# A change to a kernel

A Trainium2 kernel in Tile. Each change is traced through the code before it is run; then its result is given, and at the end why.

## The inputs

The reference program's inputs, by name, type and shape:

~~~text
x: float32 [8, 256, 256]
ctx_1024: float32 [8, 120, 256]
L0_ffn_w1_w: float32 [1024, 256]
L0_ffn_w1_s: float32 [1024]
L0_ffn_w2_w: float32 [1024, 256]
L0_ffn_w2_s: float32 [1024]
L0_ffn_h1_w: float32 [1024, 1024]
L0_ffn_h1_s: float32 [1024]
L0_ffn_h2_w: float32 [1024, 1024]
L0_ffn_h2_s: float32 [1024]
L0_ffn_w3_w: float32 [256, 1024]
L0_ffn_w3_s: float32 [256]
~~~

## The kernel

This version passes the check below.

~~~python
from contextlib import ExitStack
import concourse.bass as bass
import concourse.tile as tile
from concourse import mybir
from concourse._compat import with_exitstack
from concourse.masks import make_identity
F32 = mybir.dt.float32
F32R = mybir.dt.float32r
BF16 = mybir.dt.bfloat16
I32 = mybir.dt.int32
AF = mybir.ActivationFunctionType
ALU = mybir.AluOpType
AX = mybir.AxisListType
PSUM = bass.MemoryType.PSUM
DRAM = bass.MemoryType.DRAM
P = 128
NB = 8
S = 256
D = 256
L = 120
NT = 4
N = 2 * S
EPS = 1e-5
GELU_C = 0.044715
GELU_S = 0.7978845608028654
NCH = 22
RING = 4
FORCE_GENERAL = False
WEIGHT = {1: "11", 2: "12", 3: "s4", 4: "22", 5: "s1", 6: "s2", 7: "21"}
GROUP = {2: "a", 1: "b", 6: "b", 7: "b", 4: "b", 5: "c", 3: "c"}
BANKS = {"a": (0, 1), "c": (2, 3), "b": (4, 5)}
OPENS, CLOSES = (1, 5, 2), (2, 3, 4)
ORDER = (1, 5, 2, 6, 3, 7, 4)
ORDER_FIRST = (1, 2, 5, 6, 3, 7, 4)
ORDER_NEXT = (1, 5, 6, 3, 7, 2, 4)
class Plan:
    def __init__(self):
        self.ops, self.writer, self.readers, self.last = [], {}, {}, {}
    def add(self, engine, weight, emit, r=(), w=(), lag=0.2, early=0.0, chain=None):
        i, deps = len(self.ops), {}
        for k in r:
            if k in self.writer:
                deps[self.writer[k]] = True
            self.readers.setdefault(k, []).append(i)
        for k in w:
            if k in self.writer:
                deps[self.writer[k]] = True
            for j in self.readers.pop(k, ()):
                if j != i:
                    deps[j] = True
            self.writer[k] = i
        if chain is not None:
            if chain in self.last:
                deps.setdefault(self.last[chain], False)
            self.last[chain] = i
        self.ops.append((engine, weight, emit, deps, lag, early))
    def dma(self, engine, weight, emit, mb, r=(), w=(), chain=None):
        n = ("dma", len(self.ops))
        self.add(engine, weight, emit, r=r, w=list(w) + [n], chain=chain)
        self.add("DMA", mb / 0.4, lambda: None, r=list(r) + [n], w=w, lag=2.0,
                 chain=chain and chain + " landed")
    def issue(self, reorder=True):
        ops, n = self.ops, len(self.ops)
        if not reorder:
            for op in ops:
                op[2]()
            return
        users = [[] for _ in range(n)]
        for i, op in enumerate(ops):
            for d, waits in op[3].items():
                users[d].append((i, waits))
        rank = [0.0] * n
        for i in reversed(range(n)):
            tail = max((rank[u] + (ops[i][4] if waits else 0) for u, waits in users[i]), default=0)
            rank[i] = tail + ops[i][1] + ops[i][5]
        missing = [len(op[3]) for op in ops]
        ready = [0.0] * n
        free, avail, order = {}, {}, []
        for i in range(n):
            avail.setdefault(ops[i][0], [])
            free.setdefault(ops[i][0], 0.0)
            if not missing[i]:
                avail[ops[i][0]].append(i)
        while len(order) < n:
            at, engine = min(
                (max(free[e], min(ready[i] for i in c)), e) for e, c in avail.items() if c
            )
            i = max((j for j in avail[engine] if ready[j] <= at), key=lambda j: (rank[j], -j))
            avail[engine].remove(i)
            order.append((at, i))
            free[engine] = end = at + ops[i][1]
            for u, waits in users[i]:
                ready[u] = max(ready[u], end + (ops[i][4] if waits else 0))
                missing[u] -= 1
                if not missing[u]:
                    avail[ops[u][0]].append(u)
        self.order = order
        for _, i in order:
            ops[i][2]()
act = lambda n, ptr=0: 0.17 + 0.09 * ptr + n / 1200
dve = lambda n: 0.16 + n / 960
PE = 0.119
@with_exitstack
def xattn_ffn_kernel(ctx: ExitStack, tc: tile.TileContext, x, ctx_b, wall, scal, s3, out):
    nc = tc.nc
    const = ctx.enter_context(tc.tile_pool(name="const", bufs=1))
    ident = const.tile([P, P], F32, name="ident")
    eps_exp = const.tile([P, 2], F32, name="eps_exp")
    ones = const.tile([P, 1], F32, name="ones")
    sc = const.tile([P, 32], F32, name="sc")
    sc_half = const.tile([P, 8], F32, name="sc_half")
    sc_glu = const.tile([P, 8], F32, name="sc_glu")
    s3b = const.tile([P, D], F32, name="s3b")
    bad = const.tile([P, 1024], BF16, name="bad")
    flag = const.tile([1, 1], I32, name="flag")
    class Attention:
        def __init__(self, pool, n):
            new = lambda name, shape: [pool.tile(shape, F32, name=f"{name}{i}") for i in range(n)]
            self.xb, self.cb = new("xb", [P, 2, D]), new("cb", [P, 2 * L + D])
            self.xn, self.xnT = new("xn", [P, 2, D]), new("xnT", [P, 2, S])
            self.e, self.q = new("ge", [L, S]), new("gq", [L, S])
            self.st, self.mv = new("ln_st", [P, 2, 6]), new("ln_mv", [P, 2, 2])
            self.ve, self.rs = new("ln_ve", [P, 2]), new("ln_rs", [P, 2])
        def load(self, plan, b, i, pieces):
            xv = x[b * S : (b + 1) * S, :].rearrange("(j p) d -> p j d", p=P)
            def load_x(js):
                nc.sync.dma_start(self.xb[i][:, js, :], xv[:, js, :])
            for js in pieces:
                plan.dma("SP", 0.45, lambda js=js: load_x(js), 0.128 * (js.stop - js.start),
                         w=[("xb", i, j) for j in range(js.start, js.stop)])
            plan.dma("SP", 0.45, lambda: nc.sync.dma_start(self.cb[i], ctx_b[b]), 0.25,
                     w=[("cb", i)])
        def run(self, plan, i, js, bank, bank_key, x1, x1_key, finish, early):
            blocks = range(js.start, js.stop)
            nj = len(blocks)
            n = nj * P
            cols = slice(js.start * P, js.stop * P)
            keys = lambda name: [(name, i, j) for j in blocks]
            xb, xn = self.xb[i][:, js, :], self.xn[i][:, js, :]
            cT = self.cb[i][:, : 2 * L].rearrange("p (k l) -> p k l", k=2)
            cN = self.cb[i][:L, 2 * L :]
            xnT, e, q = self.xnT[i][:, :, cols], self.e[i][:, cols], self.q[i][:, cols]
            st, mv = self.st[i][:, js, :], self.mv[i][:, js, :]
            ve, rs = self.ve[i][:, js], self.rs[i][:, js]
            halves = bank[:, : 2 * n].rearrange("p (k c) -> p k c", k=2)
            g = bank[:L, :n]
            y = bank[:, : nj * D].rearrange("p (j d) -> p j d", d=D)
            add = plan.add
            def layernorm(src, src_keys, name):
                def stats():
                    for j in range(nj):
                        nc.vector.bn_stats(st[:, j, :], src[:, j, :])
                def aggregate():
                    for j in range(nj):
                        nc.vector.bn_aggr(mv[:, j, :], st[:, j, :])
                    nc.vector.tensor_scalar_add(ve, mv[:, :, 1], EPS)
                def root():
                    nc.gpsimd.tensor_tensor(rs, ve, eps_exp[:, :nj], op=ALU.pow)
                def norm():
                    for j in range(nj):
                        nc.vector.tensor_scalar(
                            xn[:, j, :], src[:, j, :], mv[:, j, 0:1], rs[:, j : j + 1],
                            op0=ALU.subtract, op1=ALU.mult)
                add("DVE", 0.42 * nj, stats, src_keys, keys("st"))
                add("DVE", 0.17 * nj + 0.15, aggregate, keys("st"), keys("mv"))
                add("POOL", 0.45 + 0.3 * nj, root, keys("mv"), keys("rs") + keys(name))
                add("DVE", 0.42 * nj, norm, src_keys + keys("mv") + keys("rs"), keys("xn"))
            def transposes():
                for j in range(nj):
                    for k in range(2):
                        nc.tensor.transpose(
                            halves[:, k, j * P : (j + 1) * P], xn[:, j, k * P : (k + 1) * P], ident)
            def scores():
                for k in range(2):
                    nc.tensor.matmul(g, lhsT=cT[:, k, :], rhs=xnT[:, k, :],
                                     start=(k == 0), stop=(k == 1))
            def values():
                for j in range(nj):
                    nc.tensor.matmul(y[:, j, :], lhsT=e[:, j * P : (j + 1) * P], rhs=cN,
                                     start=True, stop=True)
            layernorm(xb, keys("xb"), "first")
            add("PE", 0.22 * nj, transposes, keys("xn"), [bank_key])
            add("ACT", act(2 * n), lambda: nc.scalar.copy(xnT, halves), [bank_key], keys("xnT"))
            add("PE", 0.43 * nj, scores, keys("xnT") + [("cb", i)], [bank_key])
            add("ACT", act(n), lambda: nc.scalar.activation(e, g, AF.Square), [bank_key], keys("e"))
            add("DVE", dve(n), lambda: nc.vector.scalar_tensor_tensor(
                q, e, 1.0 / GELU_C, g, op0=ALU.add, op1=ALU.mult), [bank_key] + keys("e"), keys("q"))
            add("ACT", act(n), lambda: nc.scalar.activation(q, q, AF.Tanh, scale=GELU_S * GELU_C),
                [], keys("q"))
            add("DVE", dve(n), lambda: nc.vector.scalar_tensor_tensor(
                e, q, 1.0, e, op0=ALU.add, op1=ALU.mult), keys("q"), keys("e"))
            add("PE", 0.43 * nj, values, keys("e") + [("cb", i)], [bank_key])
            add("DVE", dve(2 * n), lambda: nc.vector.scalar_tensor_tensor(
                x1, y, 0.5, xb, op0=ALU.mult, op1=ALU.add), [bank_key] + keys("xb"), x1_key)
            layernorm(x1, x1_key, "second")
            add("PE", 0.22 * nj, transposes, keys("xn"), [bank_key])
            finish(halves, bank_key, n, early)
    def finish_rows(o, po, x1):
        nc.vector.tensor_mul(o, po, s3b)
        nc.vector.tensor_add(o, o, x1)
    with ExitStack() as es, ExitStack() as wide:
        open_pool = lambda stack, name, **kw: stack.enter_context(
            tc.tile_pool(name=name, bufs=1, **kw))
        keep = open_pool(es, "keep")
        psum = open_pool(es, "psum", space=PSUM)
        dram = open_pool(es, "spill", space=DRAM)
        es.enter_context(tc.manual_schedule())
        mm = [psum.tile([P, N], F32, name=f"mm{i}") for i in range(6)]
        pa = [psum.tile([P, N], F32, name=f"pa{i}") for i in range(2)]
        hi = [keep.tile([P, 4, S], F32R, name=f"hi{i}") for i in range(RING)]
        lo = [keep.tile([P, 4, S], F32R, name=f"lo{i}") for i in range(RING)]
        half = {n: keep.tile([P, 4, N], F32, name=n) for n in ("hb0", "hb1", "hc0", "hc1")}
        p1 = keep.tile([P, 4, S], F32, name="p1")
        u2 = keep.tile([P, 4, S], F32, name="u2")
        p5 = keep.tile([P, 4, S], F32, name="p5")
        x1 = keep.tile([P, 2 * NB, D], F32, name="x1")
        spill = dram.tile([NT, 2, P, 4 * N], F32, name="spill")
        first = es.enter_context(ExitStack())
        h1p = open_pool(first, "h1p")
        h1 = {n: h1p.tile([P, 4, 4, P], F32R, name=f"h1_{n}")
              for n in ("11", "12", "21", "22", "s1", "s2", "s4")}
        early_pool = open_pool(wide, "early", side="right")
        w12 = early_pool.tile([P, 4, 1024], F32R, name="w12")
        xT = [early_pool.tile([P, 2, N], F32R, name=f"xT{i}") for i in range(2)]
        att = Attention(early_pool, 3)
        later = {}
        plan = Plan()
        add = plan.add
        def load_block(blocks, layer, name):
            r, c = ("11", "12", "21", "22").index(name.replace("s1", "21")) // 2, int(name[1] == "2")
            rows = wall[4 + 8 * layer + 4 * r :][:4, :, c * 512 : (c + 1) * 512]
            nc.gpsimd.dma_start(
                blocks()[name], rows.rearrange("m p (k c) -> p m (k c)", k=4)
                .rearrange("p m (k c) -> p m k c", k=4))
        def load_layer(layer, blocks, gate=()):
            for name in ("11", "12", "21", "22", "s1"):
                plan.dma("POOL", 0.8, lambda name=name: load_block(blocks, layer, name), 1.05,
                         r=gate, w=[("h", layer, name, m) for m in range(4)], chain="weights")
        def add_dma(mb, into, src, r, w):
            plan.dma("POOL", 0.8, lambda: nc.gpsimd.dma_start(into(), src(), accum_op=ALU.add),
                     2 * mb, r=r, w=w, chain="weights")
        def sum_weights(layer, blocks):
            keys = lambda n: [("h", layer, n, m) for m in range(4)]
            view = lambda n: lambda: blocks()[n].rearrange("p m k c -> p m (k c)")
            def negate(into, src):
                add("ACT", act(2048), lambda: nc.scalar.activation(
                    view(into)(), view(src)().bitcast(F32), AF.Copy, scale=-1.0),
                    r=keys(src), w=keys(into))
            def plus(into, src):
                add_dma(1.05, view(into), lambda: view(src)().bitcast(F32), keys(src), keys(into))
            negate("s2", "11")
            plus("s1", "22")
            plus("s2", "s1")
            negate("s4", "s2")
            plus("s4", "12")
            negate("21", "21")
            plus("21", "11")
        def check_weight(c):
            i = c % 2
            w32, d = (lambda: later["w32"][i]), (lambda: later["d"][i])
            plan.dma("SP", 0.45, lambda: nc.sync.dma_start(w32(), wall[c]), 0.52,
                     r=["last"], w=[("w32", i)])
            add("ACT", act(1024), lambda: nc.scalar.activation(d(), w32(), AF.Sign, scale=-1.0),
                r=[("w32", i)], w=[("d", i)])
            add_dma(0.52, d, w32, [("w32", i)], [("d", i)])
            add("DVE", 0.16 + 512 / 960, lambda: nc.vector.tensor_tensor(
                bad, bad, d(), op=ALU.logical_or), r=[("d", i)], w=["bad"])
        def attention(b, pieces, banks, early):
            t, c, i = b // 2, b % 2, b % 3
            att.load(plan, b, i, pieces)
            for js, (bank, key) in zip(pieces, banks):
                cols = slice(c * S + js.start * P, c * S + js.stop * P)
                xkey = [("xT", c, j) for j in range(js.start, js.stop)]
                def finish(p, bank_key, n, early, cols=cols, xkey=xkey):
                    hi, lo = (v[:, :, cols] for v in xT)
                    add("ACT", act(2 * n), lambda: nc.scalar.copy(hi, p), r=[bank_key], w=xkey)
                    add("DVE", dve(2 * n), lambda: nc.vector.tensor_sub(lo, p, hi.bitcast(F32)),
                        r=[bank_key], w=xkey, early=early)
                x1v = x1[:, 2 * b + js.start : 2 * b + js.stop, :]
                att.run(plan, i, js, bank, key, x1v,
                        [("x1", 2 * b + j) for j in range(js.start, js.stop)], finish, early)
        def gated(names, c=None):
            cs = (0, 1) if c is None else (c,)
            n, cols = len(cs) * S, slice(cs[0] * S, (cs[-1] + 1) * S)
            def products(m, sides):
                for side in range(2):
                    for i in range(2):
                        for k in range(2):
                            first = i == 0 and k == 0
                            nc.tensor.matmul(
                                sides[side],
                                lhsT=w12[:, m // 2, (((m % 2) * 2 + side) * 2 + k) * P :][:, :P],
                                rhs=xT[i][:, k, cols],
                                start=first and (c is None or side == 0),
                                stop=i == 1 and k == 1 and (c is None or side == 1),
                                skip_group_check=True)
            for m in range(8):
                if c is None:
                    banks = BANKS["cba"[m % 3]]
                    sides = [mm[i] for i in banks]
                else:
                    banks = (m % 4,) * 2
                    sides = [mm[m % 4][:, i * n : (i + 1) * n] for i in range(2)]
                b0, b1 = sides
                o = half[names[m // 4]][:, m % 4, cols]
                okey = [(names[m // 4], m % 4, c) for c in cs]
                add("PE", 8 * PE * n / S, lambda m=m, sides=sides: products(m, sides),
                    r=[("w12", m // 2)] + [("xT", c, j) for c in cs for j in range(2)],
                    w=[("mm", i) for i in set(banks)], chain="main", lag=0.3)
                add("ACT", act(n, 1), lambda o=o, b0=b0, m=m: nc.scalar.activation(
                    o, b0, AF.Tanh, scale=sc_half[:, m : m + 1]), r=[("mm", banks[0])], w=okey)
                add("DVE", dve(n), lambda o=o, b0=b0: nc.vector.scalar_tensor_tensor(
                    o, o, 1.0, b0, op0=ALU.add, op1=ALU.mult), r=[("mm", banks[0])], w=okey)
                add("DVE", dve(n) + 0.06, lambda o=o, b1=b1, m=m: nc.vector.scalar_tensor_tensor(
                    o, o, sc_glu[:, m : m + 1], b1, op0=ALU.mult, op1=ALU.mult),
                    r=[("mm", banks[1])], w=okey)
        slots = {"main": 0, "out": 0}
        def quarter(name, c, ms=slice(0, 4)):
            return lambda: half[name][:, ms, c * S : (c + 1) * S]
        def quarter_keys(name, c):
            return [(name, m, c) for m in range(4)]
        def operand(name, c, ring="main", pieces=(slice(0, 4),)):
            i = slots[ring] % RING if ring == "main" else RING + slots[ring] % 2
            slots[ring] += 1
            for ms in pieces:
                n = (ms.stop - ms.start) * S
                keys = [(name, m, c) for m in range(ms.start, ms.stop)]
                parts = lambda kind: [(kind, i, m) for m in range(ms.start, ms.stop)]
                src = quarter(name, c, ms)
                views = lambda ms=ms: (hi[i][:, ms], lo[i][:, ms])
                def top(src=src, views=views):
                    nc.scalar.copy(views()[0], src())
                def rest(src=src, views=views):
                    h, l = views()
                    nc.vector.tensor_sub(l, src(), h.bitcast(F32))
                add("ACT", act(n), top, r=keys + (["last"] if ring == "out" else []), w=parts("hi"))
                add("DVE", dve(n), rest,
                    r=keys + parts("hi"), w=parts("lo"))
            return i
        def operand_keys(i, ms=range(4)):
            return [(kind, i, m) for kind in ("hi", "lo") for m in ms]
        def hidden(layer, blocks, src, dst, order, banks=BANKS, before={}):
            def combine(into, a, b):
                keys = quarter_keys(*a) + quarter_keys(*b)
                add("DVE", dve(1024), lambda: nc.vector.tensor_tensor(
                    quarter(*into)(), quarter(*a)(), quarter(*b)(), op=ALU.subtract),
                    r=keys, w=quarter_keys(*into))
            b11, b12, b21, b22 = (src[0], 0), (src[0], 1), (src[1], 0), (src[1], 1)
            make = {5: (b11, b12, b11), 6: (b11, b22, b11), 7: (b12, b22, b12), 4: (b21, b21, b11)}
            where = {1: b11, 2: b21, 3: b22, 5: b11, 6: b11, 7: b12, 4: b21}
            flat = lambda tile, b: tile[:, 2 * b : 2 * b + 2, :]
            bank2 = lambda i: mm[i].rearrange("p (m c) -> p m c", m=2)
            def product(p, slot, b):
                w, bank = blocks()[WEIGHT[p]], mm[banks[GROUP[p]][b]]
                for part in (hi[slot], lo[slot]):
                    for m in range(2):
                        for k in range(4):
                            nc.tensor.matmul(
                                bank[:, m * S : (m + 1) * S], lhsT=w[:, 2 * b + m, k, :],
                                rhs=part[:, k, :],
                                start=(p in OPENS and part is hi[slot] and m == 0 and k == 0),
                                stop=(p in CLOSES and part is lo[slot] and m == 1 and k == 3),
                                skip_group_check=True)
            def gelu(name, m, c, src):
                col = 16 + 8 * layer + 4 * (name == dst[1]) + m
                o = lambda: half[name][:, m, c * S : (c + 1) * S]
                return lambda: nc.scalar.activation(
                    o(), o() if src is None else src, AF.Gelu, scale=sc[:, col : col + 1])
            def after(p, b):
                i = banks[GROUP[p]][b]
                key, ms = ("mm", i), (2 * b, 2 * b + 1)
                r, c = {2: (0, 0), 3: (0, 1), 4: (1, 0), 7: (1, 1)}.get(p, (0, 0))
                keys = [(dst[r], m, c) for m in ms]
                if p in (1, 5, 6):
                    name, to = {1: ("p1", p1), 5: ("p5", p5), 6: ("u2", u2)}[p]
                    add("ACT", act(512), lambda: nc.scalar.copy(flat(to, b), bank2(i)),
                        r=[key], w=[(name, b)])
                    return
                if p != 4:
                    name, to = {2: ("p1", p1), 7: ("p5", p5), 3: ("u2", u2)}[p]
                    add("DVE", dve(512), lambda: nc.vector.tensor_tensor(
                        half[dst[r]][:, 2 * b : 2 * b + 2, c * S : (c + 1) * S],
                        flat(to, b), bank2(i), op=ALU.add), r=[key, (name, b)], w=keys)
                for m in ms:
                    src_m = mm[i][:, (m % 2) * S :][:, :S] if p == 4 else None
                    add("ACT", act(S, 1), gelu(dst[r], m, c, src_m),
                        r=[key] if p == 4 else [], w=[(dst[r], m, c)])
            for p in order:
                before.get(p, lambda: None)()
                if p in make:
                    combine(*make[p])
                slot = operand(*where[p])
                for b in range(2):
                    add("PE", 16 * PE, lambda p=p, slot=slot, b=b: product(p, slot, b),
                        r=operand_keys(slot) +
                          [("h", layer, WEIGHT[p], 2 * b + m) for m in range(2)],
                        w=[("mm", banks[GROUP[p]][b])], chain="main", lag=0.3)
                    after(p, b)
        def output(t, src, pieces=(slice(0, 4),)):
            for c in (1, 0):
                slot = [operand(src[0], c, ring="out"), operand(src[1], c, ring="out", pieces=pieces)]
                def products(j, r, ks, slot=slot):
                    for part in (hi[slot[r]], lo[slot[r]]):
                        for k in ks:
                            nc.tensor.matmul(
                                pa[j][:, :D], lhsT=part[:, k, j * P : (j + 1) * P],
                                rhs=later["w3"][:, r, k * D : (k + 1) * D],
                                start=(r == 0 and k == 0 and part is hi[slot[0]]),
                                stop=(r == 1 and k == 3 and part is lo[slot[1]]))
                for r, ks in [(0, slice(0, 4))] + [(1, ks) for ks in pieces]:
                    ks = range(ks.start, ks.stop)
                    for j in range(2):
                        add("PE", 2 * len(ks) * PE,
                            lambda j=j, r=r, ks=ks, products=products: products(j, r, ks),
                            r=operand_keys(slot[r], ks) + ["w3"], w=[("pa", j)], chain="out", lag=0.3)
                for j in range(2):
                    blk = 4 * t + 2 * c + j
                    add("DVE", 2 * dve(256), lambda j=j, blk=blk: finish_rows(
                        later["o"][blk % 2], pa[j][:, :D], x1[:, blk, :]),
                        r=[("pa", j), ("x1", blk), "s3b"], w=[("o", blk % 2)])
                    plan.dma("SP", 0.45, lambda blk=blk: nc.sync.dma_start(
                        out[blk * P : (blk + 1) * P, :], later["o"][blk % 2]), 0.13, r=[("o", blk % 2)])
        make_identity(nc, ident)
        nc.scalar.preload_act_table(AF.Gelu)
        nc.vector.memset(eps_exp, -0.5)
        nc.vector.memset(ones, 1.0)
        nc.vector.memset(bad, 0.0)
        one, both = (slice(0, 1), slice(1, 2)), (slice(0, 2),)
        bank = lambda kind, i: ({"mm": mm, "pa": pa}[kind][i], (kind, i))
        plan.dma("SP", 0.4, lambda: nc.sync.dma_start(sc, scal), 0.016, w=["sc"])
        attention(0, one, (bank("mm", 0), bank("mm", 1)), 20.0)
        attention(1, both, (bank("pa", 0),), 10.0)
        plan.dma("SP", 0.4, lambda: nc.sync.dma_start(s3b, s3.partition_broadcast(P)), 0.13, w=["s3b"])
        landed = [("first", 0, 0)]
        def load_w12(c):
            nc.gpsimd.dma_start(w12[:, c : c + 2, :], wall[c : c + 2].rearrange("c p f -> p c f"))
        for c in (0, 2):
            plan.dma("POOL", 0.8, lambda c=c: load_w12(c), 1.05, r=landed,
                     w=[("w12", c), ("w12", c + 1)], chain="weights")
        def scales():
            nc.vector.tensor_scalar_mul(sc_half, sc[:, 0:8], 0.5)
            nc.vector.tensor_mul(sc_glu, sc_half, sc[:, 8:16])
        add("DVE", 0.4, scales, r=["sc"], w=["scales"])
        load_layer(0, lambda: h1, landed)
        sum_weights(0, lambda: h1)
        def open_later():
            wide.close()
            pool2 = open_pool(es, "later", side="right", reuse_waits="tile")
            later["h2"] = {n: pool2.tile([P, 4, 4, P], F32R, name=f"h2_{n}")
                           for n in ("11", "12", "21", "22", "s1", "s2", "s4")}
            later["w3"] = pool2.tile([P, 2, 1024], F32R, name="w3")
        def open_last():
            first.close()
            pool3 = open_pool(es, "last", reuse_waits="tile")
            half["hd0"] = pool3.tile([P, 4, N], F32, name="hd0")
            half["hd1"] = pool3.tile([P, 4, N], F32, name="hd1")
            later["o"] = [pool3.tile([P, D], F32, name=f"o{i}") for i in range(2)]
            later["w32"] = [pool3.tile([P, 1024], F32, name=f"w32_{i}") for i in range(2)]
            for i in (RING, RING + 1):
                hi.append(pool3.tile([P, 4, S], F32R, name=f"hi{i}"))
                lo.append(pool3.tile([P, 4, S], F32R, name=f"lo{i}"))
            later["d"] = [pool3.tile([P, 1024], BF16, name=f"d{i}") for i in range(2)]
        x_h, y_h, z_h = ("hc0", "hc1"), ("hb0", "hb1"), ("hd0", "hd1")
        def next_attention(t):
            for b in (2 * t + 2, 2 * t + 3):
                attention(b, both, (bank("pa", b % 2),), 6.0)
        def second_half():
            gated(y_h, 1)
            next_attention(0)
        for t in range(NT):
            gated(y_h, 0 if t == 0 else None)
            if 0 < t < NT - 1:
                next_attention(t)
            elif t:
                add("POOL", 0.0, open_later, w=[("xT", c, j) for c in range(2) for j in range(2)] +
                    [("w12", c) for c in range(4)] + ["later"])
                load_layer(1, lambda: later["h2"], ["later"])
                plan.dma("POOL", 0.8, lambda: nc.gpsimd.dma_start(
                    later["w3"], wall[20:22].rearrange("c p f -> p c f")), 1.05, r=["later"], w=["w3"])
                sum_weights(1, lambda: later["h2"])
            if t == 0:
                hidden(0, lambda: h1, y_h, x_h, ORDER_FIRST, before={2: second_half})
            else:
                hidden(0, lambda: h1, y_h, x_h, ORDER)
            if t + 1 < NT:
                for r in range(2):
                    plan.dma("SP", 0.45, lambda t=t, r=r: nc.sync.dma_start(
                        spill[t, r], half[x_h[r]].rearrange("p m c -> p (m c)")), 1.05,
                        r=[(x_h[r], m, c) for m in range(4) for c in range(2)], w=[("spill", t, r)])
        add("POOL", 0.0, open_last, w=[("h", 0, n, m) for n in ("11", "12", "21", "22", "s1", "s2", "s4")
                                       for m in range(4)] + ["last"])
        def reload(t, names):
            for r in range(2):
                plan.dma("SP", 0.45, lambda r=r: nc.sync.dma_start(
                    half[names[r]].rearrange("p m c -> p (m c)"), spill[t, r]), 1.05,
                    r=[("spill", t, r), "last"], w=[(names[r], m, c) for m in range(4) for c in range(2)])
        reload(0, z_h)
        hidden(1, lambda: later["h2"], x_h, y_h, ORDER_NEXT,
               dict(BANKS, a=BANKS["b"], b=BANKS["a"]))
        for c in range(NCH):
            check_weight(c)
        output(3, y_h)
        reload(1, y_h)
        hidden(1, lambda: later["h2"], z_h, x_h, ORDER)
        output(0, x_h)
        reload(2, x_h)
        hidden(1, lambda: later["h2"], y_h, z_h, ORDER)
        output(1, z_h)
        def count():
            tot = const.tile([P, 1], F32, name="tot")
            nc.vector.tensor_reduce(tot, bad, axis=AX.X, op=ALU.max)
            nc.vector.tensor_scalar(tot, tot, 0.0, None, op0=ALU.not_equal)
            later["tot"] = tot
        add("DVE", 1.4, count, r=["bad"], w=["tot"], early=15.0)
        add("PE", 0.2, lambda: nc.tensor.matmul(
            pa[0][0:1, 0:1], lhsT=later["tot"], rhs=ones, start=True, stop=True), r=["tot"], w=[("pa", 0)])
        add("DVE", 0.2, lambda: nc.vector.tensor_copy(flag, pa[0][0:1, 0:1]), r=[("pa", 0)])
        hidden(1, lambda: later["h2"], x_h, y_h, ORDER)
        output(2, y_h, (slice(0, 2), slice(2, 4)))
        plan.issue()
    inexact = nc.values_load(flag[0:1, 0:1])
    with tc.If(inexact == 0 if FORCE_GENERAL else inexact != 0):
        with ExitStack() as es:
            wpool = es.enter_context(tc.tile_pool(name="gw", bufs=1))
            gbuf = es.enter_context(tc.tile_pool(name="gbuf", bufs=1))
            acts = es.enter_context(tc.tile_pool(name="gacts", bufs=2))
            work = es.enter_context(tc.tile_pool(name="gwork", bufs=2))
            ppa = es.enter_context(tc.tile_pool(name="gppa", bufs=1, space=PSUM))
            pmm = es.enter_context(tc.tile_pool(name="gpmm", bufs=4, space=PSUM))
            pout = es.enter_context(tc.tile_pool(name="gpout", bufs=2, space=PSUM))
            wg = []
            for c in range(NCH):
                w = wpool.tile([P, 1024], F32, tag=f"g{c}", name=f"g{c}")
                nc.sync.dma_start(w, wall[c])
                wg.append(w)
            att = Attention(gbuf, 1)
            xT = gbuf.tile([P, 2, S], F32, name="xTg")
            x1 = gbuf.tile([P, 2, D], F32, name="x1g")
            bank = ppa.tile([P, N], F32, name="gpa")
            for b in range(NB):
                plan = Plan()
                att.load(plan, b, 0, (slice(0, 2),))
                att.run(plan, 0, slice(0, 2), bank, "pa", x1, ["x1"],
                        lambda p, key, n, early: plan.add("ACT", 0.6, lambda: nc.scalar.copy(xT, p)), 0.0)
                plan.issue(reorder=False)
                h = []
                for m in range(8):
                    ps = []
                    for side in range(2):
                        p = pmm.tile([P, S], F32, tag="mm", name="mmg")
                        for k in range(2):
                            nc.tensor.matmul(
                                p, lhsT=wg[m // 2][:, (((m % 2) * 2 + side) * 2 + k) * P :][:, :P],
                                rhs=xT[:, k, :], start=(k == 0), stop=(k == 1))
                        ps.append(p)
                    o = acts.tile([P, S], F32, tag=f"h{m}", name=f"h{m}")
                    nc.scalar.activation(o, ps[0], AF.Tanh, scale=sc_half[:, m : m + 1])
                    nc.vector.scalar_tensor_tensor(o, o, 1.0, ps[0], op0=ALU.add, op1=ALU.mult)
                    nc.vector.scalar_tensor_tensor(
                        o, o, sc_glu[:, m : m + 1], ps[1], op0=ALU.mult, op1=ALU.mult)
                    h.append(o)
                for layer in range(2):
                    g = []
                    for m in range(8):
                        p = pmm.tile([P, S], F32, tag="mm", name="mmg")
                        for k in range(8):
                            nc.tensor.matmul(p, lhsT=wg[4 + 8 * layer + m][:, k * P : (k + 1) * P],
                                             rhs=h[k], start=(k == 0), stop=(k == 7))
                        o = acts.tile([P, S], F32, tag=f"h{m}", name=f"h{m}")
                        col = 16 + 8 * layer + m
                        nc.scalar.activation(o, p, AF.Gelu, scale=sc[:, col : col + 1])
                        g.append(o)
                    h = g
                for j in range(2):
                    po = pout.tile([P, D], F32, tag="po", name="pog")
                    for k in range(8):
                        nc.tensor.matmul(
                            po, lhsT=h[k][:, j * P : (j + 1) * P],
                            rhs=wg[20 + k // 4][:, (k % 4) * D : (k % 4 + 1) * D],
                            start=(k == 0), stop=(k == 7))
                    o = work.tile([P, D], F32, tag="o", name="og")
                    finish_rows(o, po, x1[:, j, :])
                    nc.sync.dma_start(out[(2 * b + j) * P :][:P, :], o)
def kernel(**inputs):
    import numpy as np
    import concourse.bacc as bacc
    from concourse.bass_utils import run_bass_kernel_spmd
    a = {k: np.asarray(v) for k, v in inputs.items()}
    w = lambda n: a[f"L0_ffn_{n}"]
    lay = lambda y: y.reshape(y.shape[0] // P, P, -1, P).transpose(0, 3, 2, 1)
    w12 = np.stack([lay(w("w1_w")), lay(w("w2_w"))], axis=2)
    w12 = w12.reshape(4, 2, P, 512).transpose(0, 2, 1, 3).reshape(4, P, 1024)
    h1 = lay(w("h1_w")).reshape(8, P, 1024)
    h2 = lay(w("h2_w")).reshape(8, P, 1024)
    w3 = w("w3_w").T.reshape(2, 4, P, D).transpose(0, 2, 1, 3).reshape(2, P, 1024)
    wall = np.concatenate([w12, h1, h2, w3], axis=0)
    col = lambda n: w(n).reshape(8, P).T
    scal = np.concatenate([col("w1_s"), col("w2_s"), col("h1_s"), col("h2_s")], axis=1)
    c = a["ctx_1024"]
    ctxT = c.transpose(0, 2, 1).reshape(NB, 2, P, L).transpose(0, 2, 1, 3).reshape(NB, P, 2 * L)
    ctxN = np.pad(c, ((0, 0), (0, P - L), (0, 0)))
    arrays = {
        "x_d": a["x"].reshape(NB * S, D),
        "ctx_d": np.concatenate([ctxT, ctxN], axis=2),
        "wall_d": wall,
        "scal_d": scal,
        "s3_d": w("w3_s"),
    }
    arrays = {k: np.ascontiguousarray(v) for k, v in arrays.items()}
    nc = bacc.Bacc("TRN2", target_bir_lowering=False, num_devices=1, dynamic_dma_scratch_size=4096)
    args = [
        nc.dram_tensor(k, v.shape, mybir.dt.from_np(v.dtype), kind="ExternalInput").ap()
        for k, v in arrays.items()
    ]
    o = nc.dram_tensor("out_d", (NB * S, D), F32, kind="ExternalOutput").ap()
    with tile.TileContext(nc) as tc:
        xattn_ffn_kernel(tc, *args, o)
    r = run_bass_kernel_spmd(nc, [arrays], core_ids=[0])
    return r.results[0]["out_d"].reshape(NB, S, D)
~~~

## The check

Each version is built for the chip and then run in the instruction-level simulator with its race detector on. The run must end, and the outputs must be finite and agree with the reference within bounds. A version can fail by a data race, a semaphore race, a deadlock, NaN or inf, wrong values, a read of memory that it has not written, or a refusal by the build. The simulator fills memory that was never written with NaN and refuses most reads of bytes that still belong to an earlier tile. Tile gives a tile its slot at its first write; tiles of one tag take their slots in the order in which the code first writes them, while other ready work may be reordered; a deadlock over slots is found when the kernel is built.

## Change 1, to the kernel above

~~~diff
--- before.py
+++ after.py
@@ -25,6 +25,7 @@
 GELU_S = 0.7978845608028654
 NCH = 22
 RING = 4
+LAST = 2
 FORCE_GENERAL = False
 WEIGHT = {1: "11", 2: "12", 3: "s4", 4: "22", 5: "s1", 6: "s2", 7: "21"}
 GROUP = {2: "a", 1: "b", 6: "b", 7: "b", 4: "b", 5: "c", 3: "c"}
@@ -213,7 +214,9 @@
         p1 = keep.tile([P, 4, S], F32, name="p1")
         u2 = keep.tile([P, 4, S], F32, name="u2")
         p5 = keep.tile([P, 4, S], F32, name="p5")
-        x1 = keep.tile([P, 2 * NB, D], F32, name="x1")
+        w32 = [keep.tile([P, 1024], F32, name=f"w32_{i}") for i in range(2)]
+        d = [keep.tile([P, 1024], BF16, name=f"d{i}") for i in range(2)]
+        x1 = keep.tile([P, 4, D], F32, name="x1")
         spill = dram.tile([NT, 2, P, 4 * N], F32, name="spill")
         first = es.enter_context(ExitStack())
         h1p = open_pool(first, "h1p")
@@ -226,45 +229,49 @@
         later = {}
         plan = Plan()
         add = plan.add
-        def load_block(blocks, layer, name):
-            r, c = ("11", "12", "21", "22").index(name.replace("s1", "21")) // 2, int(name[1] == "2")
-            rows = wall[4 + 8 * layer + 4 * r :][:4, :, c * 512 : (c + 1) * 512]
-            nc.gpsimd.dma_start(
-                blocks()[name], rows.rearrange("m p (k c) -> p m (k c)", k=4)
-                .rearrange("p m (k c) -> p m k c", k=4))
-        def load_layer(layer, blocks, gate=()):
-            for name in ("11", "12", "21", "22", "s1"):
-                plan.dma("POOL", 0.8, lambda name=name: load_block(blocks, layer, name), 1.05,
-                         r=gate, w=[("h", layer, name, m) for m in range(4)], chain="weights")
-        def add_dma(mb, into, src, r, w):
+        def block_rows(layer, name):
+            r, c = int(name[0]) - 1, int(name[1]) - 1
+            return wall[4 + 8 * layer + 4 * r :][:4, :, c * 512 : (c + 1) * 512].rearrange(
+                "m p f -> p m f")
+        def add_dma(mb, into, src, r, w, chain="weights"):
             plan.dma("POOL", 0.8, lambda: nc.gpsimd.dma_start(into(), src(), accum_op=ALU.add),
-                     2 * mb, r=r, w=w, chain="weights")
-        def sum_weights(layer, blocks):
+                     2 * mb, r=r, w=w, chain=chain)
+        def load_layer(layer, blocks, order, gate):
             keys = lambda n: [("h", layer, n, m) for m in range(4)]
             view = lambda n: lambda: blocks()[n].rearrange("p m k c -> p m (k c)")
+            def load(into, name):
+                plan.dma("POOL", 0.8, lambda: nc.gpsimd.dma_start(
+                    view(into)(), block_rows(layer, name)), 1.05, r=gate, w=keys(into), chain="weights")
             def negate(into, src):
                 add("ACT", act(2048), lambda: nc.scalar.activation(
                     view(into)(), view(src)().bitcast(F32), AF.Copy, scale=-1.0),
                     r=keys(src), w=keys(into))
-            def plus(into, src):
-                add_dma(1.05, view(into), lambda: view(src)().bitcast(F32), keys(src), keys(into))
-            negate("s2", "11")
-            plus("s1", "22")
-            plus("s2", "s1")
-            negate("s4", "s2")
-            plus("s4", "12")
-            negate("21", "21")
-            plus("21", "11")
+            def plus(into, name):
+                add_dma(1.05, view(into), lambda: block_rows(layer, name), [], keys(into))
+            for name in order:
+                if name == "s1":
+                    load("s1", "21")
+                    plus("s1", "22")
+                elif name == "s2":
+                    negate("s2", "11")
+                    add_dma(1.05, view("s2"), lambda: view("s1")().bitcast(F32), keys("s1"), keys("s2"))
+                elif name == "s4":
+                    negate("s4", "s2")
+                    plus("s4", "12")
+                elif name == "s3":
+                    load("21", "21")
+                    negate("21", "21")
+                    plus("21", "11")
+                else:
+                    load(name, name)
         def check_weight(c):
             i = c % 2
-            w32, d = (lambda: later["w32"][i]), (lambda: later["d"][i])
-            plan.dma("SP", 0.45, lambda: nc.sync.dma_start(w32(), wall[c]), 0.52,
-                     r=["last"], w=[("w32", i)])
-            add("ACT", act(1024), lambda: nc.scalar.activation(d(), w32(), AF.Sign, scale=-1.0),
+            plan.dma("SP", 0.45, lambda: nc.sync.dma_start(w32[i], wall[c]), 0.52, w=[("w32", i)])
+            add("ACT", act(1024), lambda: nc.scalar.activation(d[i], w32[i], AF.Sign, scale=-1.0),
                 r=[("w32", i)], w=[("d", i)])
-            add_dma(0.52, d, w32, [("w32", i)], [("d", i)])
+            add_dma(0.52, lambda: d[i], lambda: w32[i], [("w32", i)], [("d", i)], None)
             add("DVE", 0.16 + 512 / 960, lambda: nc.vector.tensor_tensor(
-                bad, bad, d(), op=ALU.logical_or), r=[("d", i)], w=["bad"])
+                bad, bad, d[i], op=ALU.logical_or), r=[("d", i)], w=["bad"])
         def attention(b, pieces, banks, early):
             t, c, i = b // 2, b % 2, b % 3
             att.load(plan, b, i, pieces)
@@ -276,9 +283,15 @@
                     add("ACT", act(2 * n), lambda: nc.scalar.copy(hi, p), r=[bank_key], w=xkey)
                     add("DVE", dve(2 * n), lambda: nc.vector.tensor_sub(lo, p, hi.bitcast(F32)),
                         r=[bank_key], w=xkey, early=early)
-                x1v = x1[:, 2 * b + js.start : 2 * b + js.stop, :]
-                att.run(plan, i, js, bank, key, x1v,
-                        [("x1", 2 * b + j) for j in range(js.start, js.stop)], finish, early)
+                kept = t == LAST
+                x1v = x1[:, 2 * c + js.start : 2 * c + js.stop, :] if kept else att.xb[i][:, js, :]
+                x1_keys = [("x1", 2 * c + j) if kept else ("xb", i, j) for j in range(js.start, js.stop)]
+                att.run(plan, i, js, bank, key, x1v, x1_keys, finish, early)
+                if not kept:
+                    plan.dma("SP", 0.45, lambda js=js, x1v=x1v: nc.sync.dma_start(
+                        out[b * S : (b + 1) * S, :].rearrange("(j p) d -> p j d", p=P)[:, js, :], x1v),
+                        0.13 * (js.stop - js.start), r=x1_keys,
+                        w=[("out", 2 * b + j) for j in range(js.start, js.stop)])
         def gated(names, c=None):
             cs = (0, 1) if c is None else (c,)
             n, cols = len(cs) * S, slice(cs[0] * S, (cs[-1] + 1) * S)
@@ -414,12 +427,20 @@
                             lambda j=j, r=r, ks=ks, products=products: products(j, r, ks),
                             r=operand_keys(slot[r], ks) + ["w3"], w=[("pa", j)], chain="out", lag=0.3)
                 for j in range(2):
-                    blk = 4 * t + 2 * c + j
-                    add("DVE", 2 * dve(256), lambda j=j, blk=blk: finish_rows(
-                        later["o"][blk % 2], pa[j][:, :D], x1[:, blk, :]),
-                        r=[("pa", j), ("x1", blk), "s3b"], w=[("o", blk % 2)])
-                    plan.dma("SP", 0.45, lambda blk=blk: nc.sync.dma_start(
-                        out[blk * P : (blk + 1) * P, :], later["o"][blk % 2]), 0.13, r=[("o", blk % 2)])
+                    blk, i = 4 * t + 2 * c + j, (2 * c + j) % 2
+                    rows = out[blk * P : (blk + 1) * P, :]
+                    if t == LAST:
+                        add("DVE", 2 * dve(256), lambda j=j, i=i, c=c: finish_rows(
+                            later["o"][i], pa[j][:, :D], x1[:, 2 * c + j, :]),
+                            r=[("pa", j), ("x1", 2 * c + j), "s3b"], w=[("o", i)])
+                        plan.dma("SP", 0.45, lambda rows=rows, i=i: nc.sync.dma_start(
+                            rows, later["o"][i]), 0.13, r=[("o", i)])
+                    else:
+                        add("DVE", dve(256), lambda j=j, i=i: nc.vector.tensor_mul(
+                            later["o"][i], pa[j][:, :D], s3b),
+                            r=[("pa", j), "s3b"], w=[("o", i)])
+                        add_dma(0.13, lambda rows=rows: rows, lambda i=i: later["o"][i],
+                                [("o", i)], [("out", blk)], None)
         make_identity(nc, ident)
         nc.scalar.preload_act_table(AF.Gelu)
         nc.vector.memset(eps_exp, -0.5)
@@ -441,8 +462,7 @@
             nc.vector.tensor_scalar_mul(sc_half, sc[:, 0:8], 0.5)
             nc.vector.tensor_mul(sc_glu, sc_half, sc[:, 8:16])
         add("DVE", 0.4, scales, r=["sc"], w=["scales"])
-        load_layer(0, lambda: h1, landed)
-        sum_weights(0, lambda: h1)
+        load_layer(0, lambda: h1, ("11", "12", "s1", "s2", "s4", "s3", "22"), landed)
         def open_later():
             wide.close()
             pool2 = open_pool(es, "later", side="right", reuse_waits="tile")
@@ -455,11 +475,9 @@
             half["hd0"] = pool3.tile([P, 4, N], F32, name="hd0")
             half["hd1"] = pool3.tile([P, 4, N], F32, name="hd1")
             later["o"] = [pool3.tile([P, D], F32, name=f"o{i}") for i in range(2)]
-            later["w32"] = [pool3.tile([P, 1024], F32, name=f"w32_{i}") for i in range(2)]
             for i in (RING, RING + 1):
                 hi.append(pool3.tile([P, 4, S], F32R, name=f"hi{i}"))
                 lo.append(pool3.tile([P, 4, S], F32R, name=f"lo{i}"))
-            later["d"] = [pool3.tile([P, 1024], BF16, name=f"d{i}") for i in range(2)]
         x_h, y_h, z_h = ("hc0", "hc1"), ("hb0", "hb1"), ("hd0", "hd1")
         def next_attention(t):
             for b in (2 * t + 2, 2 * t + 3):
@@ -474,14 +492,16 @@
             elif t:
                 add("POOL", 0.0, open_later, w=[("xT", c, j) for c in range(2) for j in range(2)] +
                     [("w12", c) for c in range(4)] + ["later"])
-                load_layer(1, lambda: later["h2"], ["later"])
+                load_layer(1, lambda: later["h2"], ("11", "s1", "s2", "s4", "s3", "12", "22"), ["later"])
                 plan.dma("POOL", 0.8, lambda: nc.gpsimd.dma_start(
                     later["w3"], wall[20:22].rearrange("c p f -> p c f")), 1.05, r=["later"], w=["w3"])
-                sum_weights(1, lambda: later["h2"])
             if t == 0:
                 hidden(0, lambda: h1, y_h, x_h, ORDER_FIRST, before={2: second_half})
             else:
                 hidden(0, lambda: h1, y_h, x_h, ORDER)
+            if t == 1:
+                for c in range(NCH):
+                    check_weight(c)
             if t + 1 < NT:
                 for r in range(2):
                     plan.dma("SP", 0.45, lambda t=t, r=r: nc.sync.dma_start(
@@ -497,8 +517,6 @@
         reload(0, z_h)
         hidden(1, lambda: later["h2"], x_h, y_h, ORDER_NEXT,
                dict(BANKS, a=BANKS["b"], b=BANKS["a"]))
-        for c in range(NCH):
-            check_weight(c)
         output(3, y_h)
         reload(1, y_h)
         hidden(1, lambda: later["h2"], z_h, x_h, ORDER)
~~~

### Trace

1. Hunks in order.
- `LAST = 2`.
- Pool `keep`: `x1` shrinks to `[P, 4, D]`; `w32` and `d` move in from pool `last`.
- `block_rows` replaces `load_block`; `load_layer` absorbs `sum_weights`; `plus` adds from `wall`; `add_dma` takes a `chain`.
- `check_weight` loses `r=["last"]`; its add has no chain.
- `attention`: for `t != LAST`, `x1v` is `att.xb[i]` in place, stored to `out`, keys `("out", 2*b+j)`.
- `output`: for `t != LAST`, `o = pa[j] * s3b`, accumulated into `out`.
- The two `load_layer` calls get orders; `open_last` loses `w32`, `d`.
- `check_weight` is added after `hidden` at `t == 1`.

2. Space in `keep`, per partition. Before: `x1` 16·256·4 = 16384 bytes. After: 4096 + 2·4096 + 2·2048 = 16384. Equal; `last` shrinks by 12288.

3. Weight blocks. `block_rows` gives (r, c) = (0,0), (0,1), (1,0), (1,1) for 11, 12, 21, 22, as the old index did. Source and destination are both `[128, 4, 512]`. Sums: s1 = 21 + 22, s2 = −11 + s1, s4 = −s2 + 12, tile 21 = −21 + 11, the same algebra. In both orders 11 and s1 precede s2, and s2 precedes s4. The adds from `wall` cast and accumulate, and are issued from `nc.gpsimd`, where the Trainium skill, "DMA: Bandwidth & Descriptors", places both features.

4. Residual indices. b = 0 stores blocks 0, 1; b = 3 blocks 6, 7; b = 7 blocks 14, 15. `output` uses `blk = 4t + 2c + j`, equal to 2b + j with b = 2t + c. Batches 4 and 5 write `x1[:, 2c + j]`, and `output(2)` reads those four blocks. The in-place `scalar_tensor_tensor(x1, y, 0.5, xb, ...)` overlaps element for element. The reload of slot `b % 3` carries `w=[("xb", i, j)]` and follows the store that reads it.

5. Does the accumulate into `out` follow the store's completion? That DMA page warns that another write landing during an accumulate is lost. The key `("out", blk)` orders emission. For b = 0..3 the reload of `xb` must wait for the store to finish, long before `output`. For b = 6, 7 pool `later` (7·8192 + 8192 bytes, `reuse_waits="tile"`) takes over the bytes of `early`, and `output(3)` needs all of `h2`. How Tile tracks `out` itself is not among the printed lines. A possible race, late in the run.

6. What does removing `r=["last"]` do to emission order? The loads `w32[0]`, `w32[1]` now have no dependency and are ready at time 0 in `Plan.issue`. Any read of a tile that another op of the plan writes, where no key or chain puts that writer first, depends on that order. `scales` writes `sc_half` and `sc_glu` under `w=["scales"]`, and no op reads that key: the Tanh in `gated` has `scale=sc_half[:, m : m + 1]` with `r=[("mm", banks[0])]` only. So `scales` has rank 0.4, the "DMA" op of `sc` has rank 0.04 + 2.0 + 0.4 = 2.44, and its SP op about 3.0. That is below every other load. `scales` becomes ready 2.0 after that "DMA" op.

7. The plan's clock before the change. SP issues seven `xb`/`cb` loads (3.15), then `s3b`, then `sc` by 3.95. "DMA" lane: 0.65–0.97, 1.10–1.42, then from 1.55 three of 0.625 and two of 0.64, ending 4.705; `s3b` ends 5.03, `sc` 5.07. The weights wait on `("first", 0, 0)`: stats 2.97–3.39 and 3.42–3.84, aggregates to 4.16 and 4.48, roots 4.36–5.11 and 5.11–5.86, first `w12` issue 5.86–6.66, its "DMA" op ready at 6.86. So `sc` slipped in ahead of the weights, and `scales` was ready near 7.1.

8. The same clock after the change. Each `w32` load heads eleven rounds of about 10.8, so it outranks `s3b` and `sc`. Each costs 0.52/0.4 = 1.3 on the lane: 4.705–6.005, 6.005–7.305. At 7.305 the ready ops are `w12` (ready 6.86), `s3b` and `sc`; `max(..., key=rank)` takes `w12`. The margin is 0.45, or 0.77 counting `s3b`, which also outranks `sc`. Then, at 2.625 each: `w12` to 9.93 and 12.555, "11" to 15.18, "12" to 17.8, "s1" to 20.43. POOL issues these at 0.8 each between roots, ahead of the lane, so no gap opens. The pause before `plus("s1", "22")` is filled by the two check adds (2.6 each), the stores to `out` and `s3b`, all ranked above 2.44. The `sc` op runs no earlier than about 26, so `scales` is emitted no earlier than about 28.

9. When is the first Tanh of `gated(y_h, 0)` emitted? It needs `("w12", 0)`, ready at 9.93 + 2.0 = 11.93, and `xT` of batch 0. From `norm` at 5.74 the chain is nine ops of 0.2 to 0.45 with lag 0.2 (about 5), the second layernorm (about 2.7), then transposes, copy and subtraction (about 1.7): near 15 alone, perhaps 20 with batches 1 and 2 and the Sign ops sharing ACT and DVE. Add 0.95 + 0.3 for `products`. The Tanh falls at about 17 to 22, ahead of 28.

10. Tile draws dependencies from the traced order. The Tanh and the following `scalar_tensor_tensor(o, o, sc_glu[:, m : m + 1], b1, ...)` are traced before `scales`, so the read gets no wait on a write; the write is ordered after it. No other line writes `sc_half` or `sc_glu`. The first gated blocks read unwritten bytes of pool `const`, and NaN would pass into `hb0` and on to the rows of batch 0.

11. Remaining places. `sc` itself is loaded by the SP op at about 4.45, before any Gelu is emitted. `bad` is memset before `plan.issue()`. `d[i]` is written by Sign before its add and its `logical_or`. `later["o"][i]` is rewritten only after the add that reads `("o", i)`. PSUM use of `pa` and `mm` keeps its keys. The stores of batches 6 and 7 are ready before `xT` is finished, while `open_later` waits for all of `gated` at t = 3, so they precede `wide.close()`. All plan edges point backwards, so no cycle forms.

12. Weighing. The plan is deterministic, so the order of steps 8 to 10 holds on every run if the hand clock is right; its weak point is the 0.77 margin at 7.305. That fault comes in the first gated layer, well before the possible race on `out` of step 5. It could be reported as NaN instead of as the read, but the read comes first. The forecast is a read of `sc_half` before `scales` has written it.

Verdict before the run: it reads memory that it has not written, or goes out of bounds (chance of passing: 17 in 100).

### Result

The version read memory that it had not written, or went out of bounds.

~~~text
RuntimeError: Attempt to read data for sbuf tensor sc_half_62 (id: 10) accessed memory that's uninitialized
~~~

## Trying a fix

Steps 6 to 10 found it: `sc_half_62` is the tile `sc_half`, read by the `gated` Tanh before `scales` is traced. Both readers of `"scales"` get that key. The Gelu in `hidden` reads `sc` with no key, the same slip, so it takes `"sc"`.

~~~diff
--- before.py
+++ after.py
@@ -322,10 +322,11 @@
                     w=[("mm", i) for i in set(banks)], chain="main", lag=0.3)
                 add("ACT", act(n, 1), lambda o=o, b0=b0, m=m: nc.scalar.activation(
-                    o, b0, AF.Tanh, scale=sc_half[:, m : m + 1]), r=[("mm", banks[0])], w=okey)
+                    o, b0, AF.Tanh, scale=sc_half[:, m : m + 1]),
+                    r=[("mm", banks[0]), "scales"], w=okey)
                 add("DVE", dve(n), lambda o=o, b0=b0: nc.vector.scalar_tensor_tensor(
                     o, o, 1.0, b0, op0=ALU.add, op1=ALU.mult), r=[("mm", banks[0])], w=okey)
                 add("DVE", dve(n) + 0.06, lambda o=o, b1=b1, m=m: nc.vector.scalar_tensor_tensor(
                     o, o, sc_glu[:, m : m + 1], b1, op0=ALU.mult, op1=ALU.mult),
-                    r=[("mm", banks[1])], w=okey)
+                    r=[("mm", banks[1]), "scales"], w=okey)
         slots = {"main": 0, "out": 0}
         def quarter(name, c, ms=slice(0, 4)):
@@ -398,5 +399,5 @@
                     src_m = mm[i][:, (m % 2) * S :][:, :S] if p == 4 else None
                     add("ACT", act(S, 1), gelu(dst[r], m, c, src_m),
-                        r=[key] if p == 4 else [], w=[(dst[r], m, c)])
+                        r=["sc"] + ([key] if p == 4 else []), w=[(dst[r], m, c)])
             for p in order:
                 before.get(p, lambda: None)()
~~~

The keys make `Plan.issue` emit the `sc` load and `scales` before every reader, whatever the ranks, so Tile sees each write first. Both writers are added before `gated` and `hidden`, so the edges point backwards and form no cycle; no tile grows. The ranks and hence the emission order shift. The main remaining risk is the store and accumulate on `out` of step 5, which the first fault may have hidden. A pass is likelier than not. Chance of passing: 77 in 100.

The patched version passed the check.

The pass confirms that the `"scales"` keys remove the early read and that `out` draws no report; the patched version was not run on a chip. The patch cures the fault and gives up nothing of the change. The `"sc"` hunk was not tested alone. `open_later` closes `early` with no `("xb", i, j)` key in its `w`, so only the plan's clock keeps the stores of batches 6 and 7 ahead; it deserves those keys.

## Why change 1 failed

The rule comes from the code: `Plan` orders ops only by keys and chains. The missing key also stands in the kernel before the change, where only the plan's clock protected the read (hand count).

A chip would be harmed: the Trainium skill, "Trainium Architecture — The Big Picture", says engines synchronize only through semaphores, and here the Tanh, traced before `scales`, gets no wait on the write, which is ordered after it, so the Tanh would scale by stale bytes.

The trace in hindsight. Step 6 decided it by finding that no op reads `"scales"`; steps 8 to 10 carried that to the early read.

Steps 7 to 9 rest on a hand clock that assumes the order of the first loads, and the Tanh window of 17 to 22 is an estimate. The result confirms the order, not those times or the 0.77 margin, and settles that the read is reported before any NaN. Step 5 rested on unprinted tracking of `out`. The patched version keeps those store and accumulate lines and drew no race report, which settles nothing about the chip.

To carry over. When a change adds, moves or ungates ops in a kernel whose own planner emits instructions by declared keys, list every tile each op reads and check that the op names its writer's key in `r` or `w`, that other keys or chains put the writer first, or that the writer is emitted before `plan.issue()`. A key that is written once and never read, like `"scales"`, orders nothing, so unless another key or chain puts the writer first, a reader of its tile is held only by the planner's clock; a key written twice, like `("out", blk)`, still orders its writers.
